# A change to a kernel

A Trainium2 kernel in raw Bass. Each change is traced through the code before it is run; then its result is given, and at the end why.

## The inputs

From the reference program:

~~~python
kernel_name = 'mk_early_fusion_d1_tok_img256_r4_9b449a'
~~~

The reference program's inputs, by name, type and shape:

~~~text
x: float32 [128, 64, 64, 1]
txt: float32 [128, 32, 64]
L0_tok_p_w: float32 [3, 32]
L0_tok_p_b: float32 [32]
L0_tok_fw1: float32 [4, 32, 32, 12, 12, 2]
L0_tok_fw2: float32 [4, 32, 32, 12, 12, 2]
L0_tok_w_w: float32 [4, 32, 32]
L0_tok_w_b: float32 [4, 32]
L0_tok_bn_g: float32 [4, 32]
L0_tok_bn_b: float32 [4, 32]
L0_tok_q_w: float32 [32, 1]
L0_tok_q_b: float32 [1]
L0_attn_E: float32 [64, 256]
L0_attn_Dx: float32 [256, 64]
L0_attn_Dy: float32 [256, 64]
L0_ffn_Wr: float32 [64, 8]
L0_ffn_W1s: float32 [64, 256]
L0_ffn_b1s: float32 [256]
L0_ffn_W2s: float32 [256, 64]
L0_ffn_b2s: float32 [64]
L0_ffn_W1p: float32 [8, 64, 256]
L0_ffn_b1p: float32 [8, 256]
L0_ffn_W2p: float32 [8, 256, 64]
L0_ffn_b2p: float32 [8, 64]
~~~

## The kernel

This version passes the check below. Parts that the changes do not touch are left out, as marked.

~~~python
from contextlib import ExitStack
import numpy as np
import concourse.bass as bass
from concourse import mybir
F32 = mybir.dt.float32
ALU = mybir.AluOpType
ACT = mybir.ActivationFunctionType
AX = mybir.AxisListType
P = 128
S = 64
C = 32
G = P // C
PX = S * S
M1 = M2 = 12
# ... lines 15 to 19 left out
NB = 18
NP = 8
# ... lines 22 to 24 left out
ACC = DCZ + 2
def shape_constants():
# ... lines 27 to 48 left out
    for g in range(G):
        for s in range(2):
            for a2 in range(2):
                for r in range(4):
                    for b in range(4):
                        p, x = 32 * g + 16 * a2 + 4 * r + b, 16 * r + 4 * (2 * s + a2) + b
                        c, sn = np.cos(ang * x * kx), np.sin(ang * x * kx)
                        for k in range(2):
                            cols, part = slice(16 * k, 16 * k + M1), slice(M1 * k, M1 * k + M1)
                            im = slice(32 + 16 * k, 32 + 16 * k + M1)
# ... lines 59 to 71 left out
    last_px = np.zeros((G, C, 8, 32))
    for g in range(G):
        for m in range(8):
            last_px[g, :, m, 4 * m + g] = 1.0
    last_sp = np.kron(np.eye(G, C), np.ones((C, 1)))
    lin = np.linspace(0.0, 1.0, S, dtype=np.float32)
    planes = np.stack([np.broadcast_to(lin[:, None], (S, S)), np.broadcast_to(lin[None], (S, S)), np.ones((S, S))])
    px = planes.reshape(3, 4, 4, 4, S).transpose(0, 2, 1, 3, 4).reshape(3, PX)
    ft = np.fft.fft2(planes.astype(f))[:, kx.astype(int)][..., :M2]
    ft = np.stack([ft.real, ft.imag], 0).reshape(2, 3, 2, M1, 2, 6).transpose(2, 0, 1, 4, 3, 5)
# ... lines 82 to 102 left out
def walk(eng, n, body, head=2):
# ... lines 104 to 118 left out
class Semaphores:
    def __init__(self, ctx, nc):
        def sem(name):
            return ctx.enter_context(nc.semaphore(name))
# ... lines 123 to 140 left out
        self.sp_ready = sem("sp_ready")
# ... lines 142 to 154 left out
        self.t_ready = sem("t_ready")
# ... lines 156 to 163 left out
        self.aggr = sem("aggr")
        self.pe_step = sem("pe_step")
# ... lines 166 to 175 left out
        self.ev_v = sem("ev_v")
# ... lines 177 to 180 left out
        self.wall_in = sem("wall_in")
        self.gw_done = sem("gw_done")
        self.gw_ready = sem("gw_ready")
# ... lines 184 to 189 left out
        self.lx_ready_v = sem("lx_ready_v")
# ... lines 191 to 195 left out
        self.mixw_in = sem("mixw_in")
        self.ms_done = sem("ms_done")
        self.sx_done = sem("sx_done")
        self.n_step = sem("n_step")
# ... lines 200 to 206 left out
        self.lx_ready = sem("lx_ready")
# ... lines 208 to 216 left out
    def __init__(self, eng, sem, base=0):
        self.eng, self.sem, self.base, self.n = eng, sem, base, 0
# ... lines 219 to 222 left out
def transform_y(nc, K, ps, vt):
    for t in range(2):
        for a in range(4):
            for g in range(G):
# ... lines 227 to 230 left out
def transform_x(nc, K, ps, at):
    for s in range(2):
        for t in range(2):
            for j in range(2):
                for g in range(G):
# ... lines 236 to 240 left out
def turn_pixels(nc, vt, px, half, pair):
    def cols(t):
        return t[:, 2 * pair:2 * pair + 2, CH * half:CH * half + CH]
    return nc.vector.transpose(cols(vt), cols(px.rearrange("p (g m) -> p g m", g=G)))
def turn_rows(nc, at, ps, s):
    return nc.vector.transpose(at[:, s], ps[:, 2 * s:2 * s + 2].rearrange("p a (x c) -> p c a x", c=C))
def turn_modes(nc, sp, ps):
    return nc.vector.transpose(sp[:, :, :, :], ps[:, :, 0:6 * C].rearrange("p g (c k) -> p g k c", k=6))
PIECES = 16
def turn_weights(eng, done, K, piece, earlier=None):
    w, tmp, base = K["mixw"], K["mixtmp"], 3 * (piece if earlier is None else earlier)
    k, t = piece // PIECES, piece % PIECES
    rows = slice(64 * k + C, 64 * k + 2 * C)
    size = C * MODES // PIECES
# ... lines 255 to 262 left out
def load_weights(eng, done, K, fw, layer, block):
    k = block // 2
    src = fw[k][layer].rearrange("i o x y r -> i (o x y) r")
    eng.dma_start(K["mixw"][C * block:C * block + C], src).then_inc(done, 16)
# ... lines 267 to 269 left out
def image_phase(nc, sems, K, images, isp, fw, d):
    s = sems
    size, folds = C * MODES // PIECES, 2 * C * MODES // CH
    with ExitStack() as ctx:
        px = ctx.enter_context(nc.sbuf_tensor("im_u", [P, PX], F32))
        vt = ctx.enter_context(nc.sbuf_tensor("im_vt", [P, G, 1024], F32))
        at = ctx.enter_context(nc.sbuf_tensor("im_at", [P, 2, C, 32], F32))
        sp = ctx.enter_context(nc.sbuf_tensor("im_sp", [P, G, 6, 32], F32))
        spx = ctx.enter_context(nc.sbuf_tensor("im_spx", [P, G, KX, 6], F32))
        flat = K["xm"][:, 0:PX]
        mid = K["xm"][:, PX:3 * PX].rearrange("p (q m) -> p q m", q=2)
        ps = ctx.enter_context(nc.psum_tensor("im_ps", [P, 2, 4, CH], F32))
        gram, wflat = K["gram"], K["mixw"][:, :, :].rearrange("p m r -> p (m r)")
        block = ctx.enter_context(nc.Block())
        def load_image(eng, a, done):
            img = images.rearrange("(g c) (r a b) y -> a c g r (b y)", g=G, r=4, a=4)
            for g in range(G):
                eng.dma_start(px[C * a:C * a + C, 1024 * g:1024 * g + 1024].rearrange("p (r m) -> p r m", r=4), img[a][:, g]).then_inc(done, 16)
        def store_spectra(eng, j, done):
            for k in range(2):
                for ri in range(2):
                    rows = slice(64 * j + C * ri, 64 * j + C * ri + C)
                    eng.dma_start(isp[k, ri, j].rearrange("(g c) m -> c g m", g=G),
                                  spx[rows, :, M1 * k:M1 * k + M1].rearrange("p g x k -> p g (x k)")).then_inc(done, 16)
        @block.sync
        def _(eng):
            load_image(eng, 0, s.u_in0)
            load_image(eng, 1, s.u_in0)
            load_weights(eng, s.w_in, K, fw, 0, 1)
            load_weights(eng, s.w_tmp, K, fw, 0, 3)
            load_weights(eng, s.next_in, K, fw, 0, 0)
            load_weights(eng, s.next_in, K, fw, 0, 2)
            eng.dma_start(flat, images.rearrange("b x y -> b (x y)")).then_inc(s.in_a, 16)
            eng.dma_start(mid, d["grid_mid"].rearrange("(o q) m -> o q m", o=1).broadcast_to([P, 2, PX])).then_inc(s.in_b, 16)
            eng.wait_ge(s.sp_ready, 3)
# ... lines 305 to 308 left out
        def _(pool):
            pool.wait_ge(s.w_tmp, 16)
            for piece in range(PIECES):
                turn_weights(pool, s.mix_high, K, PIECES + piece, piece)
        @block.scalar
        def _(act):
# ... lines 315 to 321 left out
            with nc.allow_non_contiguous_dma("lifting weights, 128 words a piece"):
# ... lines 323 to 327 left out
            act.wait_ge(s.sp_ready, 3)
# ... lines 329 to 334 left out
            for n in range(folds):
                act.wait_ge(s.pw_done, n + 1)
                nc.scalar.copy(wflat[:, CH * n:CH * n + CH], ps[:, 0, n % 4, :]).then_inc(s.pw_ready, 1)
            act.wait_ge(s.sp_out1, 64)
        @block.vector
        def _(dve):
            def pieces(first, last):
                for piece in range(first, last):
                    turn_weights(dve, s.w_fix, K, piece)
            for t in ("lift_mix", "lift_px", "wbd"):
                nc.vector.memset(K[t][:], 0.0).then_inc(s.yo_zero, 1)
            nc.vector.memset(K["xm"][:, 2 * HALF * K["images"]:], 0.0).then_inc(s.aggr, 1)
            nc.vector.memset(K["one"][:, :], 1.0).then_inc(s.aggr, 1)
# ... lines 348 to 358 left out
            turn_modes(nc, sp, ps[:, 1]).then_inc(s.sp_ready, 1)
            dve.wait_ge(s.sp_ready, 1)
            for k in range(2):
                nc.vector.tensor_copy(spx[:, :, M1 * k:M1 * k + M1, :],
                                      sp[:, :, :, 16 * k:16 * k + M1].rearrange("p g k x -> p g x k")).then_inc(s.sp_ready, 1)
            pieces(6, PIECES)
# ... lines 365 to 388 left out
def spectra(K):
    B = K["images"]
    return K["xm"][:, 0:2 * HALF * B].rearrange("p (k h x b) -> p k h x b", k=6, h=2, x=M1)
def mix_buffers(K, ps, scratch):
    def bank_pairs(t):
        return t.rearrange("p (n k) c -> p n k c", n=2)
    return {"yb": bank_pairs(ps[:, 0]), "zb": bank_pairs(ps[:, 1]), "junk": scratch[:, 0:4 * CH].rearrange("p (q c) -> p q c", q=4),
            "zc": scratch[0:C, 4 * CH:4 * CH + P],
            "wv": K["mixw"][:, :, :].rearrange("p (o x y) r -> p x y r o", o=C, x=M1)}
# ... lines 398 to 400 left out
def mix_parameters(eng, s, K, par, layer):
    for g in range(G):
        rows = slice(C * g, C * g + C)
        for name in ("w_b", "bn_g", "bn_b"):
            eng.dma_start(K[name][rows, :], par[name][layer].rearrange("(c o) -> c o", o=1)).then_inc(s.par_in, 16)
def channel_weights(eng, s, K, par, layer, slot, done):
    for g in range(G):
        rows = slice(C * g, C * g + C)
        eng.dma_start(K["wbd"][rows, slot, rows], par["w_w"][layer]).then_inc(done, 16)
def dense_weights(eng, s, K, par, layer):
    for q in range(4):
        src = par["w_w"][layer].rearrange("c (o d) -> c o d", o=1).broadcast_to([C, G, C])
        eng.dma_start(K["wall"][C * q:C * q + C, :].rearrange("p (o d) -> p o d", o=G), src).then_inc(s.wall_in, 16)
def mix_scalar(nc, act, s, K, M, first, raw):
    if first:
        view, PB = spectra(K), K["images"] // NP
        act.wait_ge(s.const_in, 128 * 2)
        for p in range(NP):
            act.wait_ge((s.in_a, s.in_b)[p % 2], 64 * (p // 2 + 1))
            nc.scalar.copy(view[:, :, 1, :, PB * p:PB * p + PB], raw[:, p % 2, 1].rearrange("p b (x k) -> p k x b", k=6)).then_inc(s.xm_a, 1)
    act.wait_ge(s.s_ready, 1)
    acc, junk, yb = K["acc"], M["junk"], M["yb"]
    for n in range(NB):
        nb = n % 2
        act.wait_ge(s.mix_done, n + 1)
        nc.scalar.copy(unit(K, n, 0), yb[:, nb, 0]).then_inc(s.ev_a, 1)
# ... lines 427 to 430 left out
        nc.scalar.activation(junk[:, 0, lo:CH], yb[:, nb, 0, lo:CH], ACT.Square,
                             accum_out=acc[:, Y2 + 2 * n:Y2 + 2 * n + 1]).then_inc(s.ms_done, 1)
        if n == 0:
            nc.scalar.activation(junk[64:P, 0, 0:P], yb[64:P, 0, 0, 0:P], ACT.Square,
                                 accum_out=acc[64:P, Y2 + 2 * NB:Y2 + 2 * NB + 1]).then_inc(s.st_done, 1)
        at_least(act, s.ms_done, 2 * n)
        act.wait_ge(s.ev_v, n + 1)
        nc.scalar.activation(junk[:, 1, :], unit(K, n, 1), ACT.Square,
                             accum_out=acc[:, Y2 + 2 * n + 1:Y2 + 2 * n + 2]).then_inc(s.ms_done, 1)
def mix_vector(nc, dve, s, K, M, first, raw):
    ve = nc.vector
    B = K["images"]
    acc, dc, junk, zc, yb, zb, view = K["acc"], K["dc"], M["junk"], M["zc"], M["yb"], M["zb"], spectra(K)
    ve.memset(acc[:, :], 0.0).then_inc(s.s_ready, 1)
    if first:
        PB = B // NP
# ... lines 447 to 449 left out
        ve.tensor_copy(K["pwbd"][:, :], zb[:, 0, 1, 0:P]).then_inc(s.pw_ready, 1)
        dve.wait_ge(s.pw_done, 2)
        ve.tensor_copy(K["pst"][:, :], zb[:, 1, 1, 0:4]).then_inc(s.pw_ready, 1)
        dve.wait_ge(s.const_in, 128 * 2)
# ... lines 454 to 462 stand in the diff
                                       1.0, 0.0, ALU.mult, ALU.add, acc[rows, at:at + 1])
    for n in range(NB):
        nb = n % 2
        dve.wait_ge(s.mix_done, n + 1)
        ve.tensor_copy(unit(K, n, 1), yb[:, nb, 1]).then_inc(s.ev_v, 1)
# ... lines 468 to 471 left out
        product(n, 0, slice(P if n == 0 else 0, CH), slice(0, P), YZ + 2 * n).then_inc(s.zt_done, 1)
        if n == 0:
            product(n, 0, slice(0, P), slice(64, P), YZ + 2 * NB).then_inc(s.step, 1)
            ve.tensor_copy(zc[:, :], zb[0:C, 0, 0, 0:P]).then_inc(s.step, 1)
            dve.wait_ge(s.step, 2)
            ve.tensor_tensor_reduce(dc[:, :], zc[:, :], zc[:, :], 1.0, 0.0, ALU.mult, ALU.add,
                                    acc[0:C, DCZ + first:DCZ + first + 1]).then_inc(s.step, 1)
            dve.wait_ge(s.step, 3)
            ve.tensor_tensor(dc[:, :], zc[:, :], unit(K, 0, 0)[0:C, 0:P], ALU.add).then_inc(s.step, 1)
        dve.wait_ge(s.ev_v, n + 1)
# ... lines 482 to 484 left out
        product(n, 1, slice(0, CH), slice(0, P), YZ + 2 * n + 1).then_inc(s.zt_done, 1)
        if n == 4:
            dve.wait_ge(s.zt_done, 10)
            for x in range(1, M1):
# ... lines 489 to 491 left out
                ve.tensor_tensor_reduce(junk[0:64, 3, at:at + B], view[0:64, 0, 0, x], view[0:64, 0, 1, M1 - x], 1.0, 0.0,
                                        ALU.mult, ALU.add, acc[0:64, PAIR + x - 1:PAIR + x]).then_inc(s.step, 1)
def mix_tensor(nc, pe, s, K, M, first):
    yb, zb, wv, view = M["yb"], M["zb"], M["wv"], spectra(K)
    if first:
        pe.wait_ge(s.w_in, 64)
        nc.tensor.matmul(zb[:, 0, 1, 0:P], K["lift_px"][:, :], K["wbd"][:, 0, :], start=True, stop=True).then_inc(s.pw_done, 1)
        nc.tensor.matmul(zb[:, 1, 1, 0:4], K["wbd"][:, 0, :], K["lift_st"][:, :], start=True, stop=True).then_inc(s.pw_done, 1)
        pe.wait_ge(s.pw_ready, 2)
# ... lines 501 to 515 stand in the diff
        for j in range(2):
            for r in range(2):
                for k in range(2):
                    rows = slice(64 * k + C * r, 64 * k + C * r + C)
                    at = 64 * j + C * r
                    ins = nc.tensor.matmul(zb[at:at + C, nb, k, :], zw[rows, rows], unit(K, n, j)[rows], start=True, stop=True)
# ... lines 522 to 526 left out
        for x4 in range(4):
            x = 4 * xq + x4
            for j in range(2):
                for r in range(2):
                    for k in range(2):
                        rows = slice(64 * k, 64 * k + 64)
                        at = 64 * j + C * r
# ... lines 534 to 540 stand in the diff
    c = Chain(dve, s.n_step)
    c.then(ve.tensor_tensor(w[:, :], K["acc"][:, :], K["wtab"][:, :], ALU.mult))
    c.then(ve.tensor_reduce(t[:, 0:1], w[:, :], AX.X, ALU.add))
    c.then(ve.bn_stats(st[:, 0:6], K["dc"][:, :]))
    c.then(ve.bn_aggr(st[:, 6:8], st[:, 0:6]))
    if first:
        gram, pst = K["gram"], K["pst"]
        c.then(ve.memset(ones[:, :], 1.0))
        c.then(ve.tensor_tensor(t[:, 1:2], gram[:, 3:4], gram[:, 3:4], ALU.mult))
# ... lines 550 to 555 stand in the diff
    if first:
        c.then(ve.tensor_tensor(t[:, 9:10], pst[:, 0:1], t[:, 5:6], ALU.mult))
        for q in range(2):
            c.then(ve.tensor_tensor(t[:, 10:11], pst[:, 1 + q:2 + q], t[:, 6 + q:7 + q], ALU.mult))
            c.then(ve.scalar_tensor_tensor(out=t[:, 9:10], in0=t[:, 10:11], scalar=2.0, in1=t[:, 9:10],
                                           op0=ALU.mult, op1=ALU.add))
        c.then(ve.tensor_tensor(t[:, 9:10], t[:, 9:10], pst[:, 0:1], ALU.mult))
        c.then(ve.tensor_tensor(t[:, 2:3], t[:, 2:3], t[:, 9:10], ALU.add))
        for q in range(2):
            c.then(ve.tensor_tensor(t[:, 10:11], pst[:, 1 + q:2 + q], pst[:, 1 + q:2 + q], ALU.mult))
            c.then(ve.tensor_scalar(t[:, 10:11], t[:, 10:11], float(B), None, ALU.mult))
            c.then(ve.tensor_tensor(t[:, 10:11], t[:, 10:11], K["grid_sq"][:, 0:1], ALU.mult))
            c.then(ve.tensor_tensor(t[:, 2:3], t[:, 2:3], t[:, 10:11], ALU.add))
    c.then(ve.tensor_scalar(t[:, 8:9], t[:, 2:3], inv, EPS, ALU.mult, ALU.add))
    c.then(ve.tensor_scalar(t[:, 9:10], t[:, 4:5], 1.0 / PX / PX, None, ALU.mult))
    c.then(ve.tensor_tensor(t[:, 8:9], t[:, 8:9], t[:, 9:10], ALU.add))
    dve.sem_inc(s.aggr, 1)
    dve.wait_ge(s.act_step, 1)
    c.then(ve.reciprocal(t[:, 12:13], t[:, 11:12]))
    c.then(ve.tensor_tensor(scale, t[:, 12:13], K["bn_g"][:, 0:1], ALU.mult))
    c.then(ve.scalar_tensor_tensor(out=t[:, 13:14], in0=t[:, 3:4], scalar=1.0 / PX, in1=K["w_b"][:, 0:1],
                                   op0=ALU.mult, op1=ALU.add))
    c.then(ve.tensor_tensor(t[:, 13:14], K["w_b"][:, 0:1], t[:, 13:14], ALU.subtract))
    c.then(ve.tensor_tensor(t[:, 13:14], t[:, 13:14], scale, ALU.mult))
    c.then(ve.tensor_tensor(bias, K["bn_b"][:, 0:1], t[:, 13:14], ALU.add))
    dve.sem_inc(s.aggr, 1)
def norm_tensor(nc, pe, s, K, first, t, st, ones, ps):
    pe.wait_ge(s.aggr, 1)
    if first:
        nc.tensor.matmul(ps[:, 3:6], ones[:, :], K["gram"][:, 0:3], start=True, stop=True)
    else:
        pe.wait_ge(s.gw_ready, 1)
        nc.tensor.matmul(ps[:, 0:1], K["gw"][:, :], K["one"][:, :], start=True, stop=False)
    nc.tensor.matmul(ps[:, 0:1], K["groupsum"][:, :], t[:, 0:1], start=first, stop=True)
    nc.tensor.matmul(ps[:, 1:3], K["groupsum"][0:C, :], st[:, 6:8], start=True, stop=True).then_inc(s.pe_step, 1)
def inverse_x(nc, K, ps, yt, s):
    for t in range(2):
        for j in range(2):
            for g in range(G):
# ... lines 595 to 598 left out
def turn_inverse(nc, st, ps, s):
    return nc.vector.transpose(st[:, s].rearrange("p h c x -> p c h x"),
                               ps[:, 2 * s:2 * s + 2, :].rearrange("p j (m c) -> p c j m", c=C))
def inverse_y(nc, K, ps, st, half):
    for d in range(2):
        for b in range(4):
            for a1 in range(2):
                for g in range(G):
                    rows, col = slice(C * g, C * g + C), 256 * d + S * b
                    lines = st[rows, half, 8 * d + 2 * b:8 * d + 2 * b + 2, :, a1].rearrange("p x c -> p (x c)")
# ... lines 609 to 616 left out
def modes_window(K, i):
    B = K["images"]
    flat = K["xm"][:, G * i:G * i + 1]
    return bass.AP(flat.tensor, flat.offset, [list(flat.ap[0]), [KX * B, 6], [1, G], [B, 32]])
def turn_spectrum(nc, K, yt, i):
    return nc.vector.transpose(yt[:, :, :, :], modes_window(K, i))
def layer_phase(nc, sems, tag, K, V, n, images, isp, par, fw, layer, scale_bias, grid_ft):
    s = sems
    first = images is not None
    scale, bias = scale_bias
    with ExitStack() as ctx:
        v = ctx.enter_context(nc.sbuf_tensor(f"p_v{tag}", [P, 3, PX], F32))
        vt = ctx.enter_context(nc.sbuf_tensor(f"p_vt{tag}", [P, G, 1024], F32))
        at = ctx.enter_context(nc.sbuf_tensor(f"p_at{tag}", [P, 2, C, 32], F32))
        sp = ctx.enter_context(nc.sbuf_tensor(f"p_sp{tag}", [P, G, 6, 32], F32))
        st = ctx.enter_context(nc.sbuf_tensor(f"p_t{tag}", [P, 2, 16, C, 2], F32))
        yt = ctx.enter_context(nc.sbuf_tensor(f"p_yt{tag}", [P, 6, G, C], F32))
        ps = ctx.enter_context(nc.psum_tensor(f"p_ps{tag}", [P, 2, 4, CH], F32))
        n_w = ctx.enter_context(nc.sbuf_tensor(f"n_w{tag}", [P, ACC], F32))
# ... lines 636 to 641 stand in the diff
        M = mix_buffers(K, ps, vt[:, :, :].rearrange("p g m -> p (g m)"))
        raw, PB = None, K["images"] // NP
        if first:
            raw = v[:, 1:3].rearrange("p q m -> p (q m)")[:, 0:4 * PB * HALF].rearrange("p (q j b m) -> p q j b m", q=2, j=2, m=HALF)
        def store_half(eng, i, half):
            b = i % 2
            for a in range(4):
# ... lines 649 to 654 stand in the diff
            def load(i, half):
                at_least(eng, s.um_done, 2 * i - 1 + half if i else 0)
                if first:
                    img = images.rearrange("(n g) (r a b) y -> n g a r (b y)", g=G, r=4, a=4)[i]
# ... lines 659 to 663 left out
            if first:
                channel_weights(eng, s, K, par, layer, 0, s.w_in)
# ... lines 666 to 682 left out
                mix_parameters(eng, s, K, par, layer)
                for half in range(2):
                    for g in range(G):
# ... lines 686 to 691 left out
            else:
                dense_weights(eng, s, K, par, layer)
                for half in range(2):
                    load(0, half)
                mix_parameters(eng, s, K, par, layer)
                channel_weights(eng, s, K, par, layer, 0, s.w_in)
            eng.wait_ge(s.zed_done, NB)
# ... lines 699 to 706 stand in the diff
            eng.wait_ge(s.next_in, 64)
            for b in range(4):
# ... lines 709 to 715 stand in the diff
                        nc.gpsimd.tensor_copy(view[64 * k:64 * k + 64, :, j, :, G * i:G * i + G],
# ... lines 717 to 726 stand in the diff
            def evict(i, e, half):
                field = v[:, 1 + i % 2].rearrange("p (g m) -> p g m", g=G)
                if i >= 2:
                    act.wait_ge(u_out[2 * (i % 2) + half], 64 * (i // 2))
# ... lines 731 to 735 left out
            mix_scalar(nc, act, s, K, M, first, raw)
            act.wait_ge(s.aggr, 2)
            nc.scalar.activation(n_t[:, 11:12], n_t[:, 8:9], ACT.Sqrt).then_inc(s.act_step, 1)
            act.wait_ge(s.aggr, 3)
            for i in range(n):
                evict(i, 0, 0)
                evict(i, 1, 1)
# ... lines 743 to 748 stand in the diff
            def spectrum_turn(i):
                at_least(dve, s.ix_done, 2 * i)
                turn_spectrum(nc, K, yt, i).then_inc(s.yt_ready, 1)
            def inverse_turn(i):
                for half in range(2):
                    dve.wait_ge(s.ix_done, 2 * i + half + 1)
                    if i >= 1:
                        dve.wait_ge(s.um_done, 2 * (i - 1) + half + 1)
                    turn_inverse(nc, st, ps[:, 1], half).then_inc(s.t_ready, 1)
# ... lines 758 to 767 left out
            def modes_turn(i):
                dve.wait_ge(s.fx_done, i + 1)
                at_least(dve, s.sx_done, 4 * i)
                turn_modes(nc, sp, ps[:, 0]).then_inc(s.sp_ready, 1)
            def gram_sum(i):
                moments, total = ps[:, 1, 0, 0:C], K["gacc"][:, :]
                dve.wait_ge(s.gm_done, i + 1)
                dve.wait_ge(s.gm_ready, i + 1)
                ve.tensor_tensor(total, total, moments, ALU.add).then_inc(s.gm_ready, 1)
            mix_vector(nc, dve, s, K, M, first, raw)
# ... lines 778 to 799 stand in the diff
                    pixels_turn(i, 0, 1)
                    pixels_turn(i, 1, 0)
                    pixels_turn(i, 1, 1)
                if i + 2 < n:
# ... lines 804 to 807 left out
        def _(pe):
            depth, weights = (4, K["pwbd"][:, :]) if first else (C, K["wbd"][:, 0, :])
            def pixels(i, half):
                e = half
                pe.wait_ge(u_in[half], 16 * loads * i + 16 * (loads + before))
                if half == 0:
                    at_least(pe, s.sp_ready, i)
                else:
                    pe.wait_ge(s.t_ready, 2 * i + 2)
                    at_least(pe, s.gm_ready, i)
                pe.nop(nofuse=True)
                for a in range(4):
                    for g in range(G):
# ... lines 821 to 823 left out
                if half == 0:
                    pe.wait_ge(s.t_ready, 2 * i + 1)
                    pe.nop(nofuse=True)
                inverse_y(nc, K, ps[:, e], st, half).then_inc(s.um_done, 1)
# ... lines 828 to 835 left out
            def y_product(i, more):
                pe.wait_ge(s.vt_ready, 4 * i + 4)
                if more:
                    pe.wait_ge(s.uo_ready, 4 * i + 6)
                else:
                    pe.wait_ge(s.sp_ready, i + 1)
                pe.nop(nofuse=True)
                transform_y(nc, K, ps[:, 0], vt).then_inc(s.fy_done, 1)
            def moments(i, more):
                if more:
                    pe.wait_ge(s.uo_ready, 4 * i + 7)
                else:
                    pe.wait_ge(s.gm_ready, i + 1)
                pe.nop(nofuse=True)
                gram_product(nc, ps[:, 1, 0, 0:C], vt).then_inc(s.gm_done, 1)
            def x_product(i):
# ... lines 852 to 860 stand in the diff
            pe.wait_ge(s.zt_done, 2 * NB)
            spectrum(0)
            norm_tensor(nc, pe, s, K, first, n_t, n_s, n_1, ps[:, 0, 0])
            if not first:
                pe.wait_ge(s.w_in, 64)
            pe.wait_ge(s.t_ready, 1)
            pixels(0, 0)
            pixels(0, 1)
            spectrum(1)
# ... lines 870 to 878 stand in the diff
    NV = 9
    scale, bias = scale_bias
    with ExitStack() as ctx:
        def sb(name, shape):
            return ctx.enter_context(nc.sbuf_tensor("l_" + name, shape, F32))
        n_w, n_t, n_s, n_1 = sb("nw", [P, ACC]), sb("nt", [P, 16]), sb("ns", [C, 8]), sb("n1", [P, 1])
        w_sp, qs = sb("wsp", [P, C]), sb("qs", [P, 4])
        own, scratch = sb("v", [P, 4, PX]), sb("j", [P, 4 * CH + P])
        ps = ctx.enter_context(nc.psum_tensor("l_ps", [P, 8, CH], F32))
        M = mix_buffers(K, ps[:, :, :].rearrange("p (e b) c -> p e b c", e=2), scratch)
# ... lines 889 to 898 left out
        def lines(k):
            x = 4 * (k % 3)
            return pj.rearrange("p (x h b) -> p x h b", x=M1, h=3)[:, x:x + 4, k // 3]
        block = ctx.enter_context(nc.Block())
        @block.gpsimd
        def _(pool):
            nc.gpsimd.memset(L["ones"][:, :], 1.0).then_inc(s.yo_zero, 1)
        @block.sync
        def _(eng):
            def load(k):
                eng.dma_start(v[k % NV], V[order[k]]).then_inc(arrived(k)[0], 16)
            dense_weights(eng, s, K, par, layer)
            for k in range(4):
                load(k)
            mix_parameters(eng, s, K, par, layer)
# ... lines 914 to 918 left out
            with nc.allow_non_contiguous_dma("the last channel weights, turned"):
                for g in range(G):
                    eng.dma_start(L["wt"][:, g, :], d["w_w"][layer].rearrange("c o -> o c")).then_inc(s.const_in, 16)
# ... lines 922 to 935 left out
        def _(act):
            mix_scalar(nc, act, s, K, M, False, None)
            act.wait_ge(s.aggr, 2)
            nc.scalar.activation(n_t[:, 11:12], n_t[:, 8:9], ACT.Sqrt).then_inc(s.act_step, 1)
            for k in range(0, 9, 2):
                act.wait_ge(s.pj_done, k + 1)
                nc.scalar.copy(lines(k), ps[:, k % 7, :].rearrange("p (x b) -> p x b", b=B)).then_inc(s.pj_ready, 1)
            act.wait_ge(s.pj_ready, 5)
            act.wait_ge(s.pj_ready_v, 4)
            for t in range(4):
                cols = slice(3 * B * (t % 2), 3 * B * (t % 2) + 3 * B)
                act.dma_start(project[t // 2][:, :, cols], pj[C * t:C * t + 4, :].rearrange("p (x m) -> p x m", x=M1)).then_inc(s.pj_out, 16)
            act.wait_ge(s.pj_out, 64)
            src = project.rearrange("k (j r) x m -> k j r x m", j=2)
            for j in range(2):
                for r in range(2):
                    for k in range(2):
                        at = 64 * j + KX * r + M1 * k
                        act.dma_start(sj[at:at + M1, :], src[k, j, r]).then_inc(s.pj_in, 16)
            for half in range(2):
                act.wait_ge(s.lx_done, half + 1)
                nc.scalar.copy(tx[:, 3 * B * half:3 * B * half + 3 * B], ps[:, half, 0:3 * B]).then_inc(s.lx_ready, 1)
            act.wait_ge(s.lx_ready, 2)
            act.wait_ge(s.lx_ready_v, 2)
# ... lines 960 to 966 left out
            for k in range(0, 8, 2):
                act.wait_ge(s.sum_done, k + 1)
                nc.scalar.activation(hb[:, CH * k:CH * k + CH], ps[:, k, :], ACT.Identity, bias=qs[:, 3:4]).then_inc(s.hq_ready, 1)
        @block.vector
# ... lines 971 to 976 stand in the diff
            norm_vector(nc, dve, s, K, B, False, scale_bias, n_w, n_t, n_s, n_1, ps[:, 0, :])
            dve.wait_ge(s.const_in, 16 * 13)
            ve.tensor_tensor(qs[:, 0:1], scale, L["q4"][:, :], ALU.mult).then_inc(s.wq_ready, 1)
            ve.tensor_tensor(qs[:, 1:2], bias, L["q4"][:, :], ALU.mult).then_inc(s.wq_ready, 1)
# ... lines 981 to 991 left out
            for half in range(2):
                dve.wait_ge(s.lx_done, half + 1)
                ve.tensor_copy(tx[:, 3 * B * (2 + half):3 * B * (3 + half)], ps[:, 2 + half, 0:3 * B]).then_inc(s.lx_ready_v, 1)
# ... lines 995 to 999 left out
        def _(pe):
            mix_tensor(nc, pe, s, K, M, False)
            norm_tensor(nc, pe, s, K, False, n_t, n_s, n_1, ps[:, 0, :])
# ... lines 1003 to 1006 left out
            nc.tensor.matmul(ps[:, 7, 1:2], L["ones"][:, :], qs[0:C, 1:2], start=True, stop=True).then_inc(s.wq_done, 1)
# ... lines 1008 to 1050 left out
            pe.wait_ge(s.lx_ready, 2)
            pe.wait_ge(s.lx_ready_v, 2)
# ... lines 1053 to 1059 left out
def operator(nc, ctx, sems, d, h_img):
    B = d["x"].shape[0]
    n = B // G
    layers = d["w_w"].shape[0]
    def sb(name, shape, c=ctx):
        return c.enter_context(nc.sbuf_tensor("k_" + name, shape, F32))
    K = {
        "mixw": sb("mixw", [P, C * MODES, 2]), "mixtmp": sb("mixtmp", [P, C * MODES // PIECES]), "xm": sb("xm", [P, (2 * HALF + 8) * B]), "images": B,
# ... lines 1068 to 1070 left out
        "gacc": sb("gacc", [P, C]), "wall": sb("wall", [P, P]), "gw": sb("gw", [C, P]), "one": sb("one", [C, 1]),
# ... lines 1072 to 1074 left out
        K[name] = sb(name, list(d[name].shape))
    K["grid_px"] = d["grid_px"]
    sb_t = sb("scale_bias", [P, 2])
    scale_bias = (sb_t[:, 0:1], sb_t[:, 1:2])
    V = nc.dram_tensor("field", (n, P, PX), F32).ap()
    isp = nc.dram_tensor("image_spectrum", (2, 2, 2, B, HALF), F32).ap()
    project = nc.dram_tensor("projected_spectrum", (2, 4, M1, 6 * B), F32).ap()
# ... lines 1082 to 1085 left out
    fw = (d["fw1"], d["fw2"])
    for name, shape in (("lift_mix", [P, P]), ("lift_px", [P, P]), ("lift_st", [P, 4])):
        K[name] = sb(name, shape)
    image_phase(nc, s, K, images, isp, fw, d)
    end_phase(nc, s)
    layer_phase(nc, s, "_0", K, V, n, images, isp, par, fw, 0, scale_bias, d["grid_ft"])
    end_phase(nc, s)
    with nc.Fori(1, layers - 1) as layer:
        layer_phase(nc, s, "", K, V, n, None, None, par, fw, layer, scale_bias, None)
        end_phase(nc, s)
    with ExitStack() as c:
        L = {"q4": sb("q4", [P, 1], c), "qb": sb("qb", [P, 1], c), "ones": sb("ones", [C, P], c), "wt": sb("wt", [C, G, C], c)}
        for name in ("last_x", "last_y", "last_px", "last_sp"):
            L[name] = sb(name, list(d[name].shape), c)
        last_phase(nc, s, K, L, V, n, par, layers - 1, scale_bias, d, h_img, project, spread)
# ... lines 1101 to 1106 left out
def norm_statistics(nc, chain, st, w):
    ve = nc.vector
    me, se, mo, so = (st[:, :, j] for j in (1, 2, 4, 5))
# ... lines 1110 to 1113 left out
    chain.then(ve.scalar_tensor_tensor(out=w[:, 1], in0=w[:, 1], scalar=0.25, in1=w[:, 1], op0=ALU.mult, op1=ALU.mult))
# ... lines 1115 to 1118 left out
def token_norm_phase(nc, sems, W, h_img, txt, d, le_dram):
    s = sems
    h = W["e"]
    T, B, D = h.shape
    halves = (slice(0, B // 2), slice(B // 2, B))
    with ExitStack() as ctx:
# ... lines 1125 to 1129 left out
        ps = ctx.enter_context(nc.psum_tensor("t_ps", [P, 6, P], F32))
        block = ctx.enter_context(nc.Block())
        @block.sync
        def _(eng):
# ... lines 1134 to 1142 left out
            for g, half in enumerate(halves):
                eng.wait_ge(s.aggr, 7 + g)
# ... lines 1145 to 1157 left out
        def _(act):
            for g, half in enumerate(halves):
                act.wait_ge(s.aggr, 1 + g)
                nc.scalar.activation(le[:, half], h[:, half], ACT.Square).then_inc(s.act_step, 1)
            for g, half in enumerate(halves):
                act.wait_ge(s.aggr, 3 + g)
                nc.scalar.activation(w[:, 4, half], w[:, 3, half], ACT.Sqrt).then_inc(s.act_step, 1)
            for g, half in enumerate(halves):
                act.wait_ge(s.aggr, 5 + g)
                nc.scalar.activation(w[:, 5, half], w[:, 2, half], ACT.Sqrt).then_inc(s.act_step, 1)
        @block.vector
        def _(dve):
            ve = nc.vector
            c = Chain(dve, s.step)
            c.then(ve.memset(W["ones"][:, :], 1.0))
# ... lines 1173 to 1176 left out
            for half, done in zip(halves, (s.in_a, s.in_b)):
# ... lines 1178 to 1181 left out
                dve.sem_inc(s.aggr, 1)
            for g, half in enumerate(halves):
# ... lines 1184 to 1186 left out
                dve.sem_inc(s.aggr, 1)
            for g, half in enumerate(halves):
# ... lines 1189 to 1195 left out
                dve.sem_inc(s.aggr, 1)
                c.then(ve.tensor_tensor(h[:, half], h[:, half], spread_over(w1, D), ALU.mult))
            for g, half in enumerate(halves):
# ... lines 1199 to 1201 left out
                dve.sem_inc(s.aggr, 1)
def expert_weights(nc, eng, X, d, done):
    D = d["Wr"].shape[0]
    E = X["w1"].shape[1] - 1
# ... lines 1206 to 1217 left out
def update_phase(nc, sems, W, X, d, usum):
    s = sems
    T, B, D = W["e"].shape
    n, CT = B // 8, 4 * T
    with ExitStack() as ctx:
# ... lines 1223 to 1233 left out
        def _(pe):
# ... lines 1235 to 1253 left out
            def sums(i):
                pe.wait_ge(s.u_in0, 2 * i + 2)
                pe.wait_ge(s.u_in1, 2 * i + 2)
                at_least(pe, s.sp_ready, i // 2 - 1)
                pe.nop(nofuse=True)
                for q in range(2):
                    for h in range(2):
                        at = 32 * (2 * (i % 2) + h)
                        ins = nc.tensor.matmul(image_pairs(pr[at:at + 32, i // 2 % 2, 0:CT]), W["ones"][:, :], tokens_of(i, h, q),
# ... lines 1263 to 1279 left out
        def _(dve):
# ... lines 1281 to 1285 left out
            def sums_out(j):
                dve.wait_ge(s.fx_done, 2 * j + 2)
                ve.tensor_copy(row[:, j, :], pr[:, j % 2, 0:CT]).then_inc(s.sp_ready, 1)
# ... lines 1289 to 1299 left out
        def _(eng):
            loaded = expert_weights(nc, eng, X, d, s.w_in)
            eng.wait_ge(s.sp_ready, n // 2)
# ... lines 1303 to 1309 left out
def decay_phase(nc, sems, usum, coef):
    s = sems
    B, T = usum.shape
    with ExitStack() as ctx:
# ... lines 1314 to 1319 left out
        def _(eng):
            eng.dma_start(us[:, :], usum).then_inc(s.in_a, 16)
            eng.wait_ge(s.aggr, 1)
# ... lines 1323 to 1325 left out
        def _(dve):
# ... lines 1327 to 1342 left out
            dve.sem_inc(s.aggr, 1)
# ... lines 1344 to 1352 left out
def attention_phase(nc, sems, W, h_img, txt, coef, le_dram, e2t_dram):
    s = sems
    T, B, D = W["e"].shape
    NB = 8
    n, HT, CT = B // NB, 4 * T, NB * T
    READ, VALUE, ROW = (slice(NB * j, NB * j + NB) for j in range(3))
    NORM = 8
    with ExitStack() as ctx:
        def sb(name, shape):
            return ctx.enter_context(nc.sbuf_tensor("at_" + name, shape, F32))
# ... lines 1363 to 1373 left out
        st = sb("st", [T, 3 * NB, 6])
# ... lines 1375 to 1435 left out
        def _(act):
            def body(k, par, r):
                act.wait_ge(s.aggr, k + 1)
                nc.scalar.activation(w[:, par, 4], w[:, par, 3], ACT.Sqrt).then_inc(s.act_step, 1)
                if valid(k):
                    at_least(act, s.mix_done, 4 * k)
                    for q in range(2):
                        act.wait_ge(s.t2_done, 2 * k + q + 1)
                        nc.scalar.copy(lat[:, HT * q:HT * q + HT], ps_t[q][0:D, 0:HT]).then_inc(s.a2_ready, 1)
                j = k - 2
                if valid(j):
                    act.wait_ge(s.hq_ready, j + 1)
                    nc.scalar.copy(W["h2"][:, bass.ds(NB * j, NB), :], hb[:, par]).then_inc(s.uo_ready, 1)
                    at_least(act, e_out[par], 16 * (r - 1))
                    for q in range(2):
                        act.wait_ge(s.tt_done, 2 * j + q + 1)
                        nc.scalar.copy(e2t[:, par, HT * q:HT * q + HT], ps_t[q][0:D, 0:HT]).then_inc(s.t_ready, 1)
                    act.wait_ge(s.t_ready, 2 * j + 2)
                    act.dma_start(e2t_dram[:, bass.ds(CT * j, CT)], e2t[:, par, :]).then_inc(e_out[par], 16)
                    act.wait_ge(s.um_done, j + 1)
                    nc.scalar.copy(W["gate"][:, bass.ds(NB * j, NB), :], logits.rearrange("p (b e) -> p b e", b=NB))\
                        .then_inc(s.sp_ready, 1)
# ... lines 1458 to 1461 left out
        def _(dve):
            ve = nc.vector
            def stats(src, cols):
                for b in range(NB):
                    ve.bn_stats(st[:, cols.start + b, :], src[:, b, :]).then_inc(s.st_done, 1)
# ... lines 1467 to 1494 left out
            def body(k, par, r):
# ... lines 1496 to 1508 left out
                dve.sem_inc(s.aggr, 1)
# ... lines 1510 to 1526 left out
            ve.memset(st[:, :, :], 0.0).then_inc(s.w_fix, 1)
# ... lines 1528 to 1533 left out
        def _(pe):
# ... lines 1535 to 1557 left out
            def body(k, par, r):
# ... lines 1559 to 1595 left out
                if valid(j):
                    pe.wait_ge(s.t_ready, 2 * j + 2)
# ... lines 1598 to 1604 left out
def gate_phase(nc, sems, W, d, gates):
    s = sems
    T, B, D = W["e"].shape
    E = 8
    with ExitStack() as ctx:
        def sb(name, shape):
            return ctx.enter_context(nc.sbuf_tensor("g_" + name, shape, F32))
        p, q, first, tmp = (sb(x, [T, B, E]) for x in ("p", "q", "first", "tmp"))
# ... lines 1613 to 1641 left out
        def _(act):
            act.wait_ge(s.aggr, 1)
# ... lines 1644 to 1646 left out
        def _(pe):
            pe.wait_ge(s.w_in, 256)
            pe.wait_ge(s.aggr, 2)
# ... lines 1650 to 1660 left out
        def _(dve):
# ... lines 1662 to 1668 left out
            dve.sem_inc(s.aggr, 1)
# ... lines 1670 to 1688 left out
            dve.sem_inc(s.aggr, 1)
# ... lines 1690 to 1702 left out
def expert_phase(nc, sems, W, X, out, e2t_dram, gates):
    s = sems
    T, B, D = W["e"].shape
    E, NB = 8, 4
    n, CT = B // NB, NB * T
    TILES = 2 * (E + 1)
    with ExitStack() as ctx:
        def sb(name, shape, dt=F32):
            return ctx.enter_context(nc.sbuf_tensor("x_" + name, shape, dt))
# ... lines 1712 to 1754 left out
        def _(dve):
# ... lines 1756 to 1769 left out
            def body(i, par, r, last):
                dve.wait_ge(m_in[par], 16 * r + 16)
                later = not (isinstance(i, int) and i == 0)
                for j in range(2, TILES):
                    dve.wait_ge(s.a_ready, TILES * i + j + 1)
                    h = ht[:, j % 6, :]
                    ve.tensor_tensor(h, h, mask[:, par, j // 2 - 1, :], ALU.mult).then_inc(s.t_ready, 1)
# ... lines 1777 to 1785 left out
        def _(pe):
# ... lines 1787 to 1800 left out
            def outputs(i, par, e):
# ... lines 1802 to 1804 left out
                else:
                    pe.wait_ge(s.t_ready, 2 * E * i + 2 * e)
# ... lines 1807 to 1835 left out
def tokens(nc, ctx, sems, d, h_img, out):
    B, L, D = d["txt"].shape
    T = S + L
    def sb(name, shape, c=ctx):
        return c.enter_context(nc.sbuf_tensor("w_" + name, shape, F32))
# ... lines 1841 to 1847 left out
    E, F = d["W1p"].shape[0], d["W1p"].shape[2]
# ... lines 1849 to 1873 left out
    B = d["x"].shape[0]
# ... lines 1875 to 1889 left out
    B, L, D = inputs["txt"].shape
# ... lines 1891 to 1900 left out
~~~

## The check

Each version is built for the chip and then run in the instruction-level simulator with its race detector on. The run must end, and the outputs must be finite and agree with the reference within bounds. A version can fail by a data race, a semaphore race, a deadlock, NaN or inf, wrong values, a read of memory that it has not written, or a refusal by the build. The simulator fills memory that was never written with NaN and refuses most reads of bytes that still belong to an earlier tile.

## Change 1, to the kernel above

~~~diff
--- before.py
+++ after.py
@@ -454,9 +454,6 @@
         for p in range(NP):
             dve.wait_ge((s.in_a, s.in_b)[p % 2], 64 * (p // 2 + 1))
             ve.tensor_copy(view[:, :, 0, :, PB * p:PB * p + PB], raw[:, p % 2, 0].rearrange("p b (x k) -> p k x b", k=6)).then_inc(s.xm_v, 1)
-    else:
-        dve.wait_ge(s.gw_done, 1)
-        ve.tensor_tensor(K["gw"][:, :], zb[0:C, 1, 1, 0:P], K["wall"][0:C, :], ALU.mult).then_inc(s.gw_ready, 1)
     dve.wait_ge(s.s_ready, 1)
     def product(n, k, cols, rows, at):
         return ve.tensor_tensor_reduce(junk[rows, 2 + k, cols], zb[rows, n % 2, k, cols], unit(K, n, k)[rows, cols],
@@ -501,15 +498,10 @@
         pe.wait_ge(s.xm_v, NP)
         pe.wait_ge(s.xm_a, NP)
         pe.nop(nofuse=True)
-    else:
-        pe.wait_ge(s.wall_in, 64)
-        nc.tensor.matmul(zb[0:C, 1, 1, 0:P], K["gacc"][:, :], K["wall"][:, :], start=True, stop=True).then_inc(s.gw_done, 1)
     zw = K["pwbd"][:, :] if first else K["wbd"][:, 1, :]
     for n in range(NB):
         k6, xq, nb = n // 3, n % 3, n % 2
         at_least(pe, s.zt_done, 2 * (n - 1))
-        if n == 1 and not first:
-            pe.wait_ge(s.gw_ready, 1)
         if n == 2:
             pe.wait_ge(s.step, 4)
         pe.nop(nofuse=True)
@@ -534,7 +526,14 @@
                         ins = nc.tensor.matmul(yb[at:at + C, nb, k, P * x4:P * x4 + P], wv[rows, x, 6 * j + k6, r],
                                                view[rows, k6, j, x, :], start=True, stop=True)
         ins.then_inc(s.mix_done, 1)
-def norm_vector(nc, dve, s, K, B, first, scale_bias, w, t, st, ones, ps):
+    if not first:
+        pe.wait_ge(s.wall_in, 64)
+        pe.wait_ge(s.ev_v, NB - 1)
+        nc.tensor.matmul(yb[0:C, 0, 1, 0:P], K["gacc"][:, :], K["wall"][:, :], start=True, stop=True).then_inc(s.gw_done, 1)
+def gram_weights(nc, dve, s, K, product):
+    dve.wait_ge(s.gw_done, 1)
+    nc.vector.tensor_tensor(K["gw"][:, :], product, K["wall"][0:C, :], ALU.mult).then_inc(s.gw_ready, 1)
+def norm_vector(nc, dve, s, K, B, first, scale_bias, w, t, st, ones, ps, between=None):
     ve = nc.vector
     scale, bias = scale_bias
     inv = 1.0 / (B * PX)
@@ -550,6 +549,8 @@
         c.then(ve.scalar_tensor_tensor(out=gram[:, 0:1], in0=t[:, 1:2], scalar=-1.0 / PX, in1=gram[:, 0:1],
                                        op0=ALU.mult, op1=ALU.add))
     dve.sem_inc(s.aggr, 1)
+    if between is not None:
+        between()
     dve.wait_ge(s.pe_step, 1)
     width = 6 if first else 3
     c.then(ve.tensor_copy(t[:, 2:2 + width], ps[:, 0:width]))
@@ -636,6 +637,7 @@
         n_t = ctx.enter_context(nc.sbuf_tensor(f"n_t{tag}", [P, 16], F32))
         n_s = ctx.enter_context(nc.sbuf_tensor(f"n_s{tag}", [C, 8], F32))
         n_1 = ctx.enter_context(nc.sbuf_tensor(f"n_1{tag}", [P, P if first else 1], F32))
+        LATER = 6
         u_in, u_out = [s.u_in0, s.u_in1], [s.u_out0, s.u_out1, s.u_out2, s.u_in2]
         loads, before = (2, 4) if first else (1, 0)
         view = spectra(K)
@@ -649,6 +651,9 @@
                 rows, cols = slice(C * a, C * a + C), slice(CH * half, CH * half + CH)
                 field = V[i].rearrange("(g c) (h a m) -> a h c g m", g=G, a=4, h=2)[a, half]
                 eng.dma_start(field, v[rows, 1 + b].rearrange("p (g m) -> p g m", g=G)[:, :, cols]).then_inc(u_out[2 * b + half], 16)
+        def last_modes(j, k):
+            return (view[64 * k:64 * k + 64, :, j, :, G * (n - 1):G * n],
+                    sp[64 * j:64 * j + 64, :, :, 16 * k:16 * k + M1].rearrange("p g k x -> p k x g"))
         block = ctx.enter_context(nc.Block())
         @block.sync
         def _(eng):
@@ -699,8 +704,8 @@
             channel_weights(eng, s, K, par, layer + 1, 1, s.next_in)
             eng.wait_ge(s.mix_done, NB)
             for i in range(n):
-                if i < 4:
-                    load_weights(eng, s.mixw_in, K, fw, layer + 1, i)
+                if LATER <= i < LATER + 4:
+                    load_weights(eng, s.mixw_in, K, fw, layer + 1, i - LATER)
                 if i + 1 < n:
                     load(i + 1, 0)
                     load(i + 1, 1)
@@ -709,7 +714,7 @@
                 eng.wait_ge(u_out[b], 64 * len(range(b // 2, n, 2)))
         @block.gpsimd
         def _(pool):
-            for i in range(n):
+            for i in range(n - 1):
                 pool.wait_ge(s.sp_ready, i + 2)
                 for j in range(2):
                     for k in range(2):
@@ -717,10 +722,10 @@
                                               sp[64 * j:64 * j + 64, :, :, 16 * k:16 * k + M1].rearrange("p g k x -> p k x g"))\
                             .then_inc(s.sx_done, 1)
                 pool.wait_ge(s.sx_done, 4 * i + 4)
-                if i == 3:
+                if i == LATER + 3:
                     pool.wait_ge(s.mixw_in, 64)
-                if 3 <= i < 3 + PIECES:
-                    for piece in range(2 * (i - 3), 2 * (i - 3) + 2):
+                if LATER + 3 <= i < LATER + 3 + PIECES:
+                    for piece in range(2 * (i - LATER - 3), 2 * (i - LATER - 3) + 2):
                         turn_weights(pool, s.w_fix, K, piece)
         @block.scalar
         def _(act):
@@ -743,6 +748,9 @@
                 act.wait_ge(s.uo_ready, 4 * i + 4)
                 store_half(act, i, 0)
                 store_half(act, i, 1)
+            act.wait_ge(s.sp_ready, n + 1)
+            for k in range(2):
+                nc.scalar.copy(*last_modes(1, k)).then_inc(s.lx_ready, 1)
         @block.vector
         def _(dve):
             ve = nc.vector
@@ -778,22 +786,29 @@
             dve.wait_ge(s.ev_a, NB)
             dve.wait_ge(s.ev_v, NB)
             spectrum_turn(0)
+            if not first:
+                gram_weights(nc, dve, s, K, M["yb"][0:C, 0, 1, 0:P])
             dve.wait_ge(s.zt_done, 2 * NB)
             dve.wait_ge(s.ms_done, 2 * NB)
             dve.wait_ge(s.par_in, 16 * 12)
-            norm_vector(nc, dve, s, K, G * n, first, scale_bias, n_w, n_t, n_s, n_1, ps[:, 0, 0])
+            norm_vector(nc, dve, s, K, G * n, first, scale_bias, n_w, n_t, n_s, n_1, ps[:, 0, 0], lambda: inverse_turn(0))
             ve.memset(K["gacc"][:, :], 0.0).then_inc(s.gm_ready, 1)
             dve.sem_inc(s.sp_ready, 1)
-            inverse_turn(0)
             spectrum_turn(1)
             for i in range(n + 1):
                 if i >= 1:
                     rows_turn(i - 1)
-                    gram_sum(i - 1)
+                    if i < n:
+                        gram_sum(i - 1)
                 if i < n:
                     pixels_turn(i, 0, 0)
                 if i >= 1:
                     modes_turn(i - 1)
+                if i == n:
+                    dve.wait_ge(s.sp_ready, n + 1)
+                    for k in range(2):
+                        ve.tensor_copy(*last_modes(0, k)).then_inc(s.lx_ready_v, 1)
+                    gram_sum(n - 1)
                 if i + 1 < n:
                     inverse_turn(i + 1)
                 if i < n:
@@ -852,9 +867,9 @@
                 pe.wait_ge(s.a2_ready, 2 * i + 2)
                 pe.nop(nofuse=True)
                 transform_x(nc, K, ps[:, 0], at).then_inc(s.fx_done, 1)
-            def forward(i, more):
-                y_product(i, more)
-                moments(i, more)
+            def forward(i):
+                y_product(i, True)
+                moments(i, True)
                 x_product(i)
             mix_tensor(nc, pe, s, K, M, first)
             pe.wait_ge(s.ms_done, 2 * NB)
@@ -870,9 +885,11 @@
             with pe.Fori(1, n) as i:
                 pixels(i, 0)
                 pixels(i, 1)
-                forward(i - 1, True)
+                forward(i - 1)
                 spectrum(i + 1)
-            forward(n - 1, False)
+            y_product(n - 1, False)
+            x_product(n - 1)
+            moments(n - 1, False)
 def last_phase(nc, sems, K, L, V, n, par, layer, scale_bias, d, h_img, project, spread):
     s = sems
     B = G * n
@@ -971,6 +988,7 @@
         def _(dve):
             ve = nc.vector
             mix_vector(nc, dve, s, K, M, False, None)
+            gram_weights(nc, dve, s, K, M["yb"][0:C, 0, 1, 0:P])
             dve.wait_ge(s.zt_done, 2 * NB)
             dve.wait_ge(s.ms_done, 2 * NB)
             dve.wait_ge(s.par_in, 16 * 12)
~~~

### Trace

1. The diff in order.
 - mix_vector loses the wait on `gw_done` and the `K["gw"]` product from `zb[0:C, 1, 1, 0:P]`.
 - mix_tensor loses the early `gacc` x `wall` matmul and the `gw_ready` wait at n == 1. It gains the matmul after the loop, into `yb[0:C, 0, 1, 0:P]`.
 - `gram_weights` is new. norm_vector gains `between`, called after its first `aggr` increment.
 - layer_phase gains `LATER = 6` and `last_modes`. Weight loads move to trips 6..9, and weight turning to pool trips 9..24.
 - The pool loop becomes `range(n - 1)`. The last trip's four mode copies go to ACT (j=1, `lx_ready`) and DVE (j=0, `lx_ready_v`).
 - `inverse_turn(0)` moves into the norm, and `gram_sum(n-1)` moves after the last mode copies.
 - The last PE trip becomes y, x, moments. last_phase calls `gram_weights`.

2. Sizes. `view[rows, k6, j, x, :]` fills `P * x4:P * x4 + P`, so B = 128 and n = B // G = 32. `yb[:, nb, k]` is bank 2*nb + k of `ps[:, 0]`, so the product lies in bank 1, partitions 0..31, 512 bytes.

3. Is bank 1 free when the product is written? Its mix users are even n with k = 1, the last being n = 16. The printed reader is `ve.tensor_copy(unit(K, n, 1), yb[:, nb, 1]).then_inc(s.ev_v, 1)`. `pe.wait_ge(s.ev_v, NB - 1)` asks for 17, which the copies n = 0..16 supply. Trip n = 17 uses banks 2 and 3. ACT reads `yb[:, nb, 0]`, bank 0 or 2, and takes its second square from `unit(K, n, 1)` in SBUF. The Trainium skill's PSUM page makes engines collide by bank and quadrant; no other engine is in bank 1 then.

4. Can PE overwrite bank 1 before DVE has read it? The next PE work is `spectrum(0)`, whose result `turn_inverse(nc, st, ps[:, 1], half)` reads from the other half. norm_tensor writes `ps[:, 0, 0]`, bank 0, and waits `gw_ready` 1 before its first matmul on the non-first path. In last_phase the pairs are banks 0..3 of eight; norm again uses bank 0 behind `gw_ready`. All later PE work there follows norm_tensor.

5. Operands. `gacc` [P, C] against `wall` [P, P] gives [C, P]. `wall_in` 64 matches the four loads of dense_weights. DVE reads `wall` after `gw_done`, which follows that wait. The product has one PSUM and one SBUF input, both from partition 0. `gacc` is zeroed only after norm_vector, which passed `pe_step`, later than the matmul on PE. The removed n == 1 wait protected only the old bank of zb, which no longer holds the product.

6. Does gram_weights deadlock? DVE reaches it after all of mix_vector, so every `ev_v` and `zt_done` PE needs has been issued. `spectrum_turn(0)` comes before it. PE does the product before waiting for `zt_done`. No cycle.

7. Does `inverse_turn(0)` inside the norm block? It waits `ix_done` 1 and 2. PE runs `spectrum(0)` before norm_tensor. Were spectrum(0) to need the gacc memset or the `sp_ready` increment, the old kernel would have hung, since those follow `pe_step`, which PE gives only after spectrum(0). So ix_done 2 arrives. The turn reads `ps[:, 1]` and writes layer `st`; the norm uses bank 0 and `n_s`, `n_t`. `t_ready` merely reaches 2 sooner, and pixels are still held by program order after norm_tensor and by evictions waiting on aggr 3 downstream.

8. Weight trips. Sync loads blocks 0..3 at i = 6..9. Pool waits `mixw_in` 64 at i = 9 after its sx_done work. Sync reaches i = 9 after `um_done` of pixels(8), which do not need pool trip 9. Pieces are 2*(i-9), 2*(i-9)+1: i = 9 gives 0,1; i = 24 gives 30,31. Pool runs to i = 30, so all 32 pieces are turned.

9. Pool counts. Trips 0..30 give sx_done 124. `at_least(dve, s.sx_done, 4 * i)` at i = 31 wants 124. No printed wait wants 128.

10. Last trip on DVE and PE. sp_ready begins at 1 and modes_turn(i) brings it to i + 2. `y_product(31, False)` waits sp_ready 32, from modes_turn(30). It yields fy_done, rows_turn(31) gives a2_ready, and x_product gives fx_done 32. modes_turn(31) then raises sp_ready to 33, the n + 1 awaited by ACT and DVE. Was gram_sum(31) left in front of this? No: `if i < n` skips it there. moments(31) waits gm_ready 32: one memset plus gram_sum(0..30) is 32. gram_sum(31) waits gm_done 32 after the copies. The chain has no loop.

11. Banks at the end. modes_turn reads `ps[:, 0]` while moments writes `ps[:, 1, 0]`. x_product overwrites y_product only after a2_ready 64. The evictions from ps[:, 1] precede the pixel turns behind vt_ready 128. Clean.

12. The new copies. j selects sp rows 64*j and view half h = j; k selects output partitions 64*k. ACT and DVE therefore write disjoint columns and read disjoint partitions. The shapes are [64, 6, 12, 4] on both sides, the form pool had. Each DVE copy has a single tensor input, so neither can be the instruction A of the two-quadrant hang of the skill's VectorE page, the one with two SBUF tensor inputs that start in different quadrants.

13. Does a write overtake a reader of view? modes_window for image 31 touches only columns 124..127 and is read by spectrum_turn(31). Its yt feeds PE before fx_done 32, which precedes sp_ready 33. DVE also waits sp_ready 33 itself, which closes its read after write on sp.

14. Are ACT's `lx_ready` copies and DVE's `lx_ready_v` copies finished before the next phase and before their semaphores are reset? No printed line waits on them in layer_phase, while last_phase waits absolute 2 on both. The body of end_phase and the Block's close are left out. In the version before the change, gram_sum(n-1) already incremented gm_ready to n + 1 with no printed waiter, then its gacc was read and gm_ready recounted from 1 in the next phase. That is partial evidence of a drain and a full reset, but lines 804 to 807 are unseen, so the point stays open.

15. Weighing. Every traced count closes: ev_v 17, gm_ready 32, sx_done 124, sp_ready 33, pieces 0..31. The riskiest new access is the product in bank 1, closed by `pe.wait_ge(s.ev_v, NB - 1)` before and `pe.wait_ge(s.gw_ready, 1)` after. The remaining doubt is the phase end in step 14, which would be a race if nothing drains. The printed lines show no fault, so a pass is expected.

Verdict before the run: it passes the check (chance of passing: 77 in 100).

### Result

The version failed with a data race.

~~~text
PsumBankConflict: PSUM bank conflict (core 0): DVE READ(p_ps_0) and the earlier PE WRITE(p_ps_0) both use PSUM bank 0, partitions 0-31, and nothing orders them: the earlier instruction is PE instruction #840 and engine DVE is only synchronized with PE instructions through #839.
Prior Instruction I-4236 :  PE Matmult out=[dt.float32@p_ps_0_set:[[4096, 32], [1, 512]]] in=[dt.float32@p_v_0_set:[[12288, 4], [1, 512]], dt.float32@k_pwbd_set:[[128, 4], [1, 32]]] start_tensor_calc=True stop_tensor_calc=False tile_size=(32, 32) tile_position=(0, 0) 
Current Instruction I-2264 : DVE TensorCopy wait:S[pe_step]>=1 out=[dt.float32@n_t_0_set+2:[[16, 128], [1, 6]]] in=[dt.float32@p_ps_0_set:[[4096, 128], [1, 6]]]  update:S[n_step]++1
~~~

## Trying a fix

The message sets the norm's DVE copy, `ps[:, 0:width]` with six columns, against PE's first pixel matmul (`k_pwbd`, 512 columns), both in bank 0, partitions 0-31. DVE's only tie to PE there is `pe_step`, reached at #839; the pixel matmul is #840. Before the change, `inverse_turn(0)` followed norm_vector, so `pe.wait_ge(s.t_ready, 1)` also proved the copy done. Passing `lambda: inverse_turn(0)` as `between` moves that increment ahead of the copy, and at i = 0 `at_least(pe, s.sp_ready, i)` asks for nothing. Step 7 is wrong: program order on PE does not hold back pixels(0, 0) until DVE has read, and evictions come after it. PE must wait for something later than the copy. `aggr` reaches 2 after the chain has used the copied values, and keeps the early turn. last_phase passes no `between`, so it keeps its order.

~~~diff
--- before.py
+++ after.py
@@ -880,4 +880,5 @@
                 pe.wait_ge(s.w_in, 64)
             pe.wait_ge(s.t_ready, 1)
+            pe.wait_ge(s.aggr, 2)
             pixels(0, 0)
             pixels(0, 1)
~~~

The second `aggr` increment follows the copy and its dependants in the chain, so bank 0 is free when pixels(0, 0) starts. It needs only `pe_step` and the two `ix_done` counts, all issued earlier by PE, so no cycle arises. The third increment follows the counted ones and cannot race. The guard serves both kinds of layer. The remaining risk is a later fault that this one hid, chiefly the last trip's copies and the unseen phase end. Chance of passing: 80 in 100.

The patched version passed the check.

The pass confirms that the `aggr` wait supplies the missing order; the patched version was not run on a chip. That the second increment waits until the copy has finished rests on `Chain`, whose body in lines 219 to 222 is left out; the pass bears it out. The early turn stays, and `pixels(0, 0)` is held until that increment. Two wordings are too wide: `t[:, 3:4]` is used after the second increment, by `in0=t[:, 3:4]`, and that increment also needs `par_in` and `ms_done`, whose waits precede norm_vector. The kept `t_ready` wait is now implied.

## Why change 1 failed

The Trainium skill's PSUM page forbids two engines one bank and quadrant at once. On a chip, overlapping accesses can raise `PSUM_COLLISION` and give wrong reads; by the code, a pixel product that lands first overwrites the six sums (not run).

The trace in hindsight. Step 7 asked whether the moved turn blocks and what it touches, and then wrongly took the earlier `t_ready` count as harmless. It never asked what `pe.wait_ge(s.t_ready, 1)` used to guarantee. The printed order showed it: the turn stood after norm_vector, pixels write `ps[:, e]` with e = half = 0, and norm_vector reads `ps[:, 0, 0]`.

Step 4 checked only bank 1 against later PE work, not the norm's own bank 0. Step 15's "The printed lines show no fault" is false for the same reason. The other counts recheck: ev_v 17, gm_ready 32, sx_done 124, sp_ready 33. The lines that step 14 leaves open are the same in the patched version, which passed the check.

To carry over. When an instruction that increments a semaphore is moved earlier on its queue, list every wait on that semaphore and the accesses that it was moved past, whose completion its value used to imply. Check that whatever the waiter does next that conflicts with one of those accesses is still ordered after it, by this wait or another.
